# Cross-attention, then a gated feed-forward with quantised activations, over sixteen batches

A Trainium2 kernel in raw Bass, and a series of changes to it. Each change is traced through the code, then its result is given.

Sixteen batches of 128 by 256 stay in `X` while an attention phase and then a feed-forward phase run, each engine following its own instruction list with explicit semaphores. In attention, the tensor engine projects queries, keys and values three batches ahead into PSUM bank `MISC`, computes the scores of the next batch and the transposed scores of the current one, and multiplies by the values. The vector engine takes row maxima, copies `MISC` out and inverts denominators; the scalar engine exponentiates and rounds parts; GpSimd splits the parts, pads values and adds the result to `X`. The sync queue moves the parts through `scratch_parts` into the stacked operands `qstk` and `kstk`, and the maxima rows from `mTs` into `qstk`. Bank `MISC` is shared by projections, values and transposed maxima, so the counts of `s_qkf`, `s_vt` and `s_mTe` decide when it may be rewritten.

## The inputs

The reference program's inputs, by name, type and shape:

~~~text
x: float32 [16, 128, 256]
ctx_2048: float32 [16, 128, 256]
mask_Bx1x2048_fk1: float32 [16, 1, 256]
L0_xattn_Wq: float32 [128, 128]
L0_xattn_bq: float32 [128]
L0_xattn_Wk: float32 [128, 128]
L0_xattn_bk: float32 [128]
L0_xattn_Wv: float32 [128, 128]
L0_xattn_bv: float32 [128]
L0_ffn_w_norm: float32 [256]
L0_ffn_w_gv: float32 [2048, 256]
L0_ffn_w_out: float32 [256, 1024]
~~~

## The kernel

This version passes the check below. Parts that the changes do not touch are left out, as marked.

~~~python
from contextlib import ExitStack
import concourse.bass as bass
from concourse import mybir
F32 = mybir.dt.float32
BF16 = mybir.dt.bfloat16
ALU = mybir.AluOpType
ACT = mybir.ActivationFunctionType
AX = mybir.AxisListType
P = 128
HEADS = 16
HD = 8
STRIPS = 4
SLOTS = HEADS // STRIPS
NEG = 1000000.0
EPS = 1e-5
QB = 127.0
ROUND = 12582912.0
DEPTH = 4
PRODUCT_ROWS = 6 * HD
MASK_ROWS = 6
MAX_ROW = 96
S_ROWS = MAX_ROW
ST_ROWS = 128
STACK_DMAS = 8
SLOT_STEP = P + HD
PAD_V = SLOTS * SLOT_STEP
S_BANK, ST_BANK, O_BANK, MISC = 0, 4, 6, 7
GATE_BANK, VALUE_BANK, UT_BANK, HT_BANK, OUT_BANK = 0, 2, 4, 5, 6
def build(nc, x, ctx_in, mask, wq, bq, wk, bk, wv, bv, w_norm, w_gv, w_out, out):
    B, C, T = x.shape
    D = T
    HID = w_out.shape[1]
    TB = T // P
    GCH = w_gv.shape[0] // P
    OCH = w_out.shape[0] // P
    HCH = HID // P
    KCH = D // P
    HALF = HID // 2
    XC = 4
    BC = B // XC
    assert C == P and T == 2 * P and B == 16 and HALF == 512
    scratch_parts = nc.dram_tensor("scratch_parts", [DEPTH, 6, P, T], BF16, kind="Internal").ap()
    scratch_mask = nc.dram_tensor("scratch_mask", [B, 2 * MASK_ROWS, T], BF16, kind="Internal").ap()
    with ExitStack() as ctx:
        def sb(name, shape, dt=F32, stack=ctx):
            return stack.enter_context(nc.sbuf_tensor(name, shape, dt))
        def sem(name):
            return ctx.enter_context(nc.semaphore(name))
        X = sb("X", [P, B, T])
# ... lines 50 to 76 left out
            def sba(name, shape, dt=F32):
                return sb(name, shape, dt, attn)
# ... lines 79 to 109 left out
            def sbf(name, shape, dt=F32):
                return sb(name, shape, dt, ffn)
# ... lines 112 to 126 left out
        ps = ctx.enter_context(nc.psum_tensor("ps", [P, 8, 512], F32))
# ... lines 128 to 197 left out
        def bank(k, n=512, lo=0):
            return ps[:, k, lo:lo + n]
        block = ctx.enter_context(nc.Block())
        def batch(rnd, r):
            return rnd * DEPTH + r
        def uses(rnd, r):
            return rnd + r // DEPTH
        @block.sync
        def _(sp):
# ... lines 207 to 228 left out
            def write_parts(rnd, r):
                sp.wait_ge(s_lo, batch(rnd, r) + 1)
                if isinstance(rnd, int) and batch(rnd, r) < DEPTH:
                    pass
                else:
                    sp.wait_ge(s_stk[r % DEPTH], uses(rnd, r) * 16 * STACK_DMAS)
                sp.dma_start(scratch_parts[r % DEPTH].rearrange("a p t -> p a t"),
                             parts[:, r % 2]).then_inc(s_scrw[r % 2], 16)
            def load_masks_and_keys(rnd, r):
                buf = r % DEPTH
                b = batch(rnd, r)
                if not (isinstance(rnd, int) and b < DEPTH):
                    sp.wait_ge(s_ST, HEADS * (b - 3) + 1)
                for n, stk in enumerate((qstk, kstk)):
                    rows = scratch_mask[b, n * MASK_ROWS:(n + 1) * MASK_ROWS, :]
                    sp.dma_start(stk[PRODUCT_ROWS:PRODUCT_ROWS + MASK_ROWS, buf],
                                 rows.unsqueeze(1).to_broadcast([MASK_ROWS, HEADS, T])).then_inc(s_stk[buf], 16)
                sp.wait_ge(s_scrw[r % 2], 16 * (2 * rnd + r // 2 + 1))
                load_rows(kstk, buf, 3, 0)
            def load_queries(rnd, r):
                load_rows(qstk, r % DEPTH, 0, 1)
            def load_rows(stk, buf, lo, keep):
                src = scratch_parts[buf].rearrange("a (d g) t -> a d (g t)", d=HD)
                rows = stk[:, buf].rearrange("p g t -> p (g t)")
                at = 0
                for n in (3, 2, 1):
                    first = lo if keep else lo + 3 - n
                    sp.dma_start(rows[at:at + n * HD, :],
                                 src[first:first + n].rearrange("a d x -> (a d) x")).then_inc(s_stk[buf], 16)
                    at += n * HD
            def load_max(rnd, r, h):
                sp.wait_ge(s_mTe, 2 * batch(rnd, r) + h + 1)
                for part in range(2):
                    dst = qstk[MAX_ROW + part:MAX_ROW + part + 1, r % DEPTH, 8 * h:8 * h + 8, :]
                    sp.dma_start(dst.rearrange("p g (k t) -> p (g k) t", k=TB),
                                 mTs[HEADS * part:HEADS * (part + 1), h, :]).then_inc(s_mrow[r % DEPTH][h], 16)
            def merge_slot3(rnd, r):
                sp.wait_ge(s_shuf, batch(rnd, r) + 1)
                for j in range(STRIPS):
                    rows = slice(32 * j + 24, 32 * j + 32)
                    sp.dma_start(numden[rows, 0], numden[rows, 1]).then_inc(s_bl, 16)
            def iteration(rnd, r, first=False, ahead=True, last=False):
                stacks = ahead or r + 2 < DEPTH
                if stacks:
                    load_masks_and_keys(rnd, r + 2)
                load_max(rnd, r, 1)
                if stacks:
                    load_queries(rnd, r + 2)
                if not first:
                    merge_slot3(rnd, r - 1)
                if not last:
                    load_max(rnd, r + 1, 0)
                if ahead:
                    write_parts(rnd, r + 3)
            sp.wait_ge(stack_set, 2)
            write_parts(0, 0)
            load_masks_and_keys(0, 0)
            load_queries(0, 0)
            write_parts(0, 1)
            sp.wait_ge(stack_set, 4)
            load_masks_and_keys(0, 1)
            load_queries(0, 1)
            write_parts(0, 2)
            load_max(0, 0, 0)
            sp.wait_ge(stack_set, 2 * DEPTH)
            iteration(0, 0, first=True)
            with sp.Fori(0, 3) as rnd:
                for r in range(DEPTH):
                    iteration(rnd, r + 1)
# ... lines 298 to 301 left out
            def store(b, par):
                sp.wait_ge(f_o, b + 1)
                sp.dma_start(out[b], fin[:, par, :]).then_inc(f_st[par], 16)
            store(0, 0)
# ... lines 306 to 312 left out
        def _(pool):
# ... lines 314 to 317 left out
            nc.gpsimd.memset(ones[:], 1.0).then_inc(pool_set, 1)
            nc.gpsimd.memset(att[:], 0.0).then_inc(s_x1, 1)
            pool.wait_ge(s_x1, 1)
            nc.gpsimd.memset(roundb[:], ROUND).then_inc(pool_set, 1)
            pool.wait_ge(pool_set, 4)
            nc.gpsimd.tensor_copy(identb[:], ident[:]).then_inc(pool_set, 1)
            for buf in range(DEPTH):
                nc.gpsimd.memset(qstk[:, buf], 0.0).then_inc(stack_set, 1)
                nc.gpsimd.memset(kstk[:, buf], 1.0).then_inc(stack_set, 1)
                if buf == 0:
                    nc.gpsimd.memset(vpad[:], 0.0).then_inc(vpad_set, 1)
                    pool.wait_ge(vpad_set, 1)
                    for q in range(SLOTS):
                        c = q * P + (24 + q if q < SLOTS - 1 else 0)
                        nc.gpsimd.memset(vpad[:, :, :, c:c + 3 * 32 + 1:32], 1.0).then_inc(vpad_set, 1)
            pool.wait_ge(vpad_set, 1 + SLOTS)
            def rest(rnd, r):
                if not (isinstance(rnd, int) and batch(rnd, r) == 0):
                    pool.wait_ge(s_lo, batch(rnd, r))
                pool.wait_ge(s_hi, batch(rnd, r) + 1)
                nc.gpsimd.tensor_tensor(rest_tile[:], qkf[:, r % 2], parts[:, r % 2, 0::5, :],
                                        ALU.subtract).then_inc(s_r1, 1)
            def low(rnd, r):
                pool.wait_ge(s_mid, batch(rnd, r) + 1)
                nc.gpsimd.tensor_tensor(parts[:, r % 2, 2:4, :], rest_tile[:], parts[:, r % 2, 1::3, :],
                                        ALU.subtract).then_inc(s_lo, 1)
            def pad_v(rnd, r):
                b = batch(rnd, r)
                pool.wait_ge(s_vt, b + 1)
                if not (isinstance(rnd, int) and b < DEPTH):
                    pool.wait_ge(s_PV, SLOTS * (b - 3))
                for k in range(TB):
                    diag = vpad[:, r % DEPTH, k].rearrange("p (q c) -> p q c", c=SLOT_STEP)[:, :, 0:P] \
                        .rearrange("p q (j e) -> p q j e", e=32)[:, :, :, 0:HD]
                    nc.gpsimd.tensor_tensor(
                        diag, vtmp[:, k].rearrange("p (j q d) -> p q j d", j=STRIPS, q=SLOTS),
                        smT[:, b, k:k + 1].unsqueeze(2).unsqueeze(3).to_broadcast([P, SLOTS, STRIPS, HD]),
                        ALU.mult).then_inc(s_va, 1)
            def add_attention(rnd, r):
                b = batch(rnd, r)
                pool.wait_ge(s_rec, b + 1)
                nc.gpsimd.tensor_tensor(att[:], numden[:, 0, 0, :], rden[:], ALU.mult).then_inc(s_at, 1)
                pool.wait_ge(s_at, 2 * b + 1)
                nc.gpsimd.tensor_tensor(att[:], att[:], maskB[:, b, :], ALU.mult).then_inc(s_at, 1)
                pool.wait_ge(s_at, 2 * b + 2)
                nc.gpsimd.tensor_tensor(X[:, b, :], X[:, b, :], att[:], ALU.add).then_inc(s_x1, 1)
            def iteration(rnd, r, first=False, ahead=True):
                if ahead:
                    rest(rnd, r + 3)
                if not first:
                    add_attention(rnd, r - 1)
                if ahead:
                    pad_v(rnd, r + 3)
                    low(rnd, r + 3)
# ... lines 372 to 382 left out
            def norm_weight(b, par):
                pool.wait_ge(f_u, b + 1)
                if not (isinstance(b, int) and b < 2):
                    pool.wait_ge(f_hq, b - 1)
                nc.gpsimd.tensor_tensor(hn[:, par, :], hu[:], wnB[:], ALU.mult).then_inc(f_hn, 1)
# ... lines 388 to 394 left out
        def _(act):
            act.wait_ge(root_in, 1)
            nc.scalar.activation(root[:], inv_var[:], ACT.Sqrt).then_inc(act_root, 1)
            def exponential(rnd, r, g):
                b = batch(rnd, r)
                act.wait_ge(s_ST, HEADS * b + g + 1)
                q, j = divmod(g, STRIPS)
                if j == 0 and not (isinstance(rnd, int) and b == 0 and q < 2):
                    act.wait_ge(s_PV, SLOTS * b + q - 1)
                nc.scalar.activation(probs[:, (q % 2) * STRIPS + j, :], bank(ST_BANK + g % 2),
                                     ACT.Exp).then_inc(s_exp, 1)
            def evacuate_o(rnd, r):
                b = batch(rnd, r)
                act.wait_ge(s_PV, SLOTS * (b + 1))
                act.wait_ge(s_x1, b + 1)
                nc.scalar.activation(numden[:, :, 0, :], bank(O_BANK).rearrange("p (a t) -> p a t", a=2),
                                     ACT.Copy).then_inc(s_Oe, 1)
            def high(rnd, r):
                b = batch(rnd, r)
                act.wait_ge(s_qkf, 2 * b + 2)
                if not (isinstance(rnd, int) and b < 2):
                    act.wait_ge(s_scrw[r % 2], 16 * (2 * rnd + (r - 2) // 2 + 1))
                nc.scalar.activation(parts[:, r % 2, 0::5, :], qkf[:, r % 2], ACT.Copy).then_inc(s_hi, 1)
            def middle(rnd, r):
                act.wait_ge(s_r1, batch(rnd, r) + 1)
                nc.scalar.activation(parts[:, r % 2, 1::3, :], rest_tile[:], ACT.Copy).then_inc(s_mid, 1)
            def load_ctx(rnd, r):
                if not (isinstance(rnd, int) and r < DEPTH):
                    act.wait_ge(s_v, batch(rnd, r) - 3)
                act.dma_start(ctxr[:, r % DEPTH, :], ctx_in[batch(rnd, r)]).then_inc(ld_c[r % DEPTH], 16)
            def iteration(rnd, r, first=False, ahead=True):
                if ahead:
                    load_ctx(rnd, r + 3)
                for n in range(HEADS // 2):
                    exponential(rnd, r, 2 * n)
                    exponential(rnd, r, 2 * n + 1)
                    if n == 1 and not first:
                        evacuate_o(rnd, r - 1)
                    if ahead and n == 4:
                        high(rnd, r + 3)
                    if ahead and n == 6:
                        middle(rnd, r + 3)
# ... lines 437 to 445 left out
            evacuate_o(3, 3)
            act.wait_ge(root_in, 2)
            nc.scalar.activation(root[:], inv_var[:], ACT.Sqrt).then_inc(act_root, 1)
            act.wait_ge(root_in, 3)
            nc.scalar.activation(root[:], inv_var[:], ACT.Sqrt).then_inc(act_root, 1)
            def tanh_gate(b, par, hf):
                act.wait_ge(f_gv, 2 * b + hf + 1)
                act.wait_ge(f_hq, b + 1)
                if not (isinstance(b, int) and b == 0):
                    act.wait_ge(f_w1, 2 * (b - 1) + hf + 1)
                nc.scalar.activation(th[:, hf, :], bank(GATE_BANK + hf), ACT.Tanh,
                                     scale=sc[:, par, CH:CH + 1]).then_inc(f_th, 1)
            def evacuate_hT(b, par):
                act.wait_ge(f_hT, b + 1)
                nc.scalar.activation(hT[:, par], bank(HT_BANK, KCH * P // 2).bitcast(BF16)
                                     .rearrange("p (k t) -> p k t", k=KCH), ACT.Copy).then_inc(f_hTe, 1)
            def evacuate_uT(b, par):
                act.wait_ge(f_uT, b + 1)
                nc.scalar.activation(uT[:, par], bank(UT_BANK).bitcast(BF16)
                                     .rearrange("p (k t) -> p k t", k=HCH), ACT.Copy).then_inc(f_uTe, 1)
            def residual(b, par):
                nc.scalar.activation(res[:, par, :], X[:, b, :], ACT.Identity, scale=resid_scale[:, bass.ds(b, 1)],
                                     bias=resid_bias[:, bass.ds(b, 1)]).then_inc(f_res, 1)
            def round_u(b, par):
                act.wait_ge(f_sc, b + 1)
                nc.scalar.activation(ur[:, par, :], wu[:, par, :], ACT.Identity, scale=sc[:, par, QSU:QSU + 1],
                                     bias=roundb[:, 0:1]).then_inc(f_t, 1)
            def ffn_iteration(b, par, first=False, last=False):
                tanh_gate(b, par, 0)
                tanh_gate(b, par, 1)
                if not last:
                    evacuate_hT(b + 1, 1 - par)
                if not first:
                    evacuate_uT(b - 1, 1 - par)
                round_u(b, par)
                residual(b, par)
            act.wait_ge(f_stat, 1)
            evacuate_hT(0, 0)
            ffn_iteration(0, 0, first=True)
            ffn_iteration(1, 1)
            ffn_iteration(2, 0)
            with act.Fori(1, 7) as pair:
                ffn_iteration(pair * 2 + 1, 1)
                ffn_iteration(pair * 2 + 2, 0)
            ffn_iteration(15, 1, last=True)
            evacuate_uT(15, 1)
        @block.vector
        def _(dve):
            steps = [0]
            def link(ins):
                steps[0] += 1
                ins.then_inc(dve_step, 1)
                dve.wait_ge(dve_step, steps[0])
            def moments():
                link(nc.vector.tensor_tensor(mean[:], stats[:, :, 1], stats[:, :, 4], ALU.add))
                link(nc.vector.tensor_scalar(mean[:], mean[:], 0.5, None, ALU.mult))
                link(nc.vector.tensor_tensor(newton[:], stats[:, :, 1], stats[:, :, 4], ALU.subtract))
                link(nc.vector.tensor_tensor(newton[:], newton[:], newton[:], ALU.mult))
                link(nc.vector.tensor_tensor(var[:], stats[:, :, 2], stats[:, :, 5], ALU.add))
                link(nc.vector.tensor_scalar(newton[:], newton[:], 0.25, None, ALU.mult))
                link(nc.vector.scalar_tensor_tensor(out=var[:], in0=var[:], scalar=1.0 / T, in1=newton[:],
                                                    op0=ALU.mult, op1=ALU.add))
            def rsqrt(dst, n):
                nc.vector.reciprocal(inv_var[:], var_eps[:]).then_inc(root_in, 1)
                dve.wait_ge(act_root, n)
                link(nc.vector.tensor_tensor(newton[:], var_eps[:], root[:], ALU.mult))
                link(nc.vector.tensor_tensor(newton[:], newton[:], root[:], ALU.mult))
                link(nc.vector.tensor_scalar(newton[:], newton[:], -0.5, 1.5, ALU.mult, ALU.add))
                link(nc.vector.tensor_tensor(dst[:], newton[:], root[:], ALU.mult))
# ... lines 515 to 523 left out
            for n in range(2):
# ... lines 525 to 528 left out
                nc.vector.tensor_scalar(
                    bperm[0:1, n].rearrange("p (d q j) -> p d q j", d=HD, q=SLOTS),
                    brow[0:1, n].rearrange("p (j q d) -> p d q j", j=STRIPS, q=SLOTS),
                    HD ** -0.5 if n == 0 else 1.0, None, ALU.mult).then_inc(bias_set, 1)
            link(nc.vector.tensor_copy(wT[:, 2], bank(0, P, 2 * P)))
            dve.wait_ge(pe_set, 2)
# ... lines 535 to 574 left out
            def normalise(rnd, r):
                b = batch(rnd, r)
                if not (isinstance(rnd, int) and b < 2):
                    dve.wait_ge(s_qk, b - 1)
                nc.vector.tensor_scalar(xl[:, r % 2, :], X[:, b, :], mean[:, bass.ds(b, 1)], rstd[:, bass.ds(b, 1)],
                                        ALU.subtract, ALU.mult).then_inc(s_xl, 1)
            def evacuate_qk(rnd, r):
                b = batch(rnd, r)
                dve.wait_ge(s_qk, b + 1)
                if not (isinstance(rnd, int) and b < 2):
                    dve.wait_ge(s_lo, b - 1)
                for n in range(2):
                    nc.vector.scalar_tensor_tensor(out=qkf[:, r % 2, n, :], in0=bank(MISC, T, n * T),
                                                   scalar=bcol[:, n:n + 1], in1=maskB[:, b, :],
                                                   op0=ALU.add, op1=ALU.mult).then_inc(s_qkf, 1)
            def evacuate_v(rnd, r):
                b = batch(rnd, r)
                dve.wait_ge(s_v, b + 1)
                if not (isinstance(rnd, int) and b == 0):
                    dve.wait_ge(s_va, 2 * b)
                nc.vector.tensor_tensor(vtmp[:], bank(MISC, TB * P).rearrange("p (k c) -> p k c", k=TB),
                                        bvB[:].unsqueeze(1).to_broadcast([P, TB, P]), ALU.add).then_inc(s_vt, 1)
            def maxima(rnd, r, u):
                dve.wait_ge(s_S, 8 * batch(rnd, r) + u + 1)
                src = ps[:, S_BANK + 2 * (u % 2):S_BANK + 2 * (u % 2) + 2, :]
                nc.vector.tensor_reduce(mneg[:, r % 2, 4 * u:4 * u + 4], src.rearrange("p h (k s) -> p (h k) s", k=TB),
                                        AX.X, ALU.max, negate=True).then_inc(s_max, 1)
            def split_maxima(rnd, r, h):
                b = batch(rnd, r)
                half = mneg[:, r % 2, HEADS * h:HEADS * (h + 1)]
                dve.wait_ge(s_max, 8 * b + 4 * h + 4)
                nc.vector.tensor_copy(m2[:, r % 2, h, 0, :], half).then_inc(s_mh, 1)
                dve.wait_ge(s_mh, 2 * b + h + 1)
                nc.vector.tensor_tensor(m2[:, r % 2, h, 1, :], half, m2[:, r % 2, h, 0, :],
                                        ALU.subtract).then_inc(s_m2, 1)
            def evacuate_mT(rnd, r, h):
                b = batch(rnd, r)
                dve.wait_ge(s_mT, 2 * b + h + 1)
                if not (isinstance(rnd, int) and b == 0):
                    dve.wait_ge(s_mrow[(r - 1) % DEPTH][h], 32 * (uses(rnd, r - 1) + 1))
                nc.vector.tensor_copy(mTs[:, h, :], bank(MISC, P // 2, T)[0:2 * HEADS].bitcast(BF16)).then_inc(s_mTe, 1)
            def spread_denominators(rnd, r):
                rows = [24] * HD + [25] * HD + [26] * HD + [0] * HD
                nc.vector.stream_shuffle(numden[:, :, 1, :], numden[:, :, 0, :], rows).then_inc(s_shuf, 1)
            def invert_denominators(rnd, r):
                b = batch(rnd, r)
                dve.wait_ge(s_bl, 64 * (b + 1))
                dve.wait_ge(s_x1, b + 1)
                nc.vector.reciprocal(rden[:], numden[:, 0, 1, :]).then_inc(s_rec, 1)
            def iteration(rnd, r, first=False, ahead=True, last=False):
                if ahead:
                    normalise(rnd, r + 3)
                if not last:
                    maxima(rnd, r + 1, 0)
                    maxima(rnd, r + 1, 1)
                evacuate_mT(rnd, r, 1)
                if not last:
                    maxima(rnd, r + 1, 2)
                if ahead:
                    evacuate_qk(rnd, r + 3)
                if not first:
                    dve.wait_ge(s_Oe, batch(rnd, r - 1) + 1)
                if not last:
                    maxima(rnd, r + 1, 3)
                    split_maxima(rnd, r + 1, 0)
                if not first:
                    spread_denominators(rnd, r - 1)
                if not last:
                    maxima(rnd, r + 1, 4)
                    evacuate_mT(rnd, r + 1, 0)
                if ahead:
                    evacuate_v(rnd, r + 3)
                if not last:
                    maxima(rnd, r + 1, 5)
                    maxima(rnd, r + 1, 6)
                if not first:
                    invert_denominators(rnd, r - 1)
                if not last:
                    maxima(rnd, r + 1, 7)
                    split_maxima(rnd, r + 1, 1)
            for c in range(XC):
                dve.wait_ge(ld_m[c], 16)
            for b in range(3):
                normalise(0, b)
                evacuate_qk(0, b)
                evacuate_v(0, b)
            for u in range(8):
                maxima(0, 0, u)
                if u == 3:
                    split_maxima(0, 0, 0)
            evacuate_mT(0, 0, 0)
            split_maxima(0, 0, 1)
            iteration(0, 0, first=True)
            with dve.Fori(0, 3) as rnd:
                for r in range(DEPTH):
                    iteration(rnd, r + 1)
            iteration(3, 1, ahead=False)
            iteration(3, 2, ahead=False)
            iteration(3, 3, ahead=False, last=True)
            dve.wait_ge(s_Oe, B)
            spread_denominators(3, 3)
            invert_denominators(3, 3)
            dve.wait_ge(s_x1, B + 1)
            for b in range(B):
                last = nc.vector.bn_stats(stats[:, b, :], X[:, b, :])
# ... lines 680 to 689 left out
            link(nc.vector.tensor_tensor(resid_bias[:], mean[:], rstd[:], ALU.mult))
            nc.vector.tensor_scalar(resid_bias[:], resid_bias[:], -1.0, None, ALU.mult).then_inc(f_stat, 1)
            def centre(b):
                if not (isinstance(b, int) and b == 0):
                    dve.wait_ge(f_hn, b)
                nc.vector.tensor_scalar(hu[:], X[:, b, :], mean[:, bass.ds(b, 1)], scale1[:, bass.ds(b, 1)],
                                        ALU.subtract, ALU.mult).then_inc(f_u, 1)
            CHAIN = 8
# ... lines 698 to 715 left out
            def gate_and_value(b, par, hf):
                dve.wait_ge(f_th, 2 * b + hf + 1)
                nc.vector.scalar_tensor_tensor(out=w1[:, hf, :], in0=th[:, hf, :], scalar=1.0,
                                               in1=bank(GATE_BANK + hf), op0=ALU.add, op1=ALU.mult).then_inc(f_w1, 1)
                dve.wait_ge(f_w1, 2 * b + hf + 1)
                nc.vector.tensor_tensor(wu[:, par, hf * HALF:(hf + 1) * HALF], w1[:, hf, :],
                                        bank(VALUE_BANK + hf), ALU.mult).then_inc(f_w, 1)
# ... lines 723 to 738 left out
            def quantise_u(b, par):
                dve.wait_ge(f_t, b + 1)
                nc.vector.tensor_scalar(uq[:, par, :], ur[:, par, :], ROUND, QB, ALU.subtract, ALU.min).then_inc(f_qu, 1)
            def finish(b, par, stored):
                dve.wait_ge(f_out, b + 1)
                dve.wait_ge(f_res, b + 1)
                if stored is not None:
                    dve.wait_ge(f_st[par], stored)
                nc.vector.scalar_tensor_tensor(out=fin[:, par, :], in0=bank(OUT_BANK, D), scalar=sc[:, par, CO:CO + 1],
                                               in1=res[:, par, :], op0=ALU.mult, op1=ALU.add).then_inc(f_o, 1)
            def ffn_iteration(b, par, stored, first=False, ahead=True):
                base = 6 + CHAIN * b if ahead else 6 + CHAIN * 14 + 5 * (b - 14)
                if ahead:
                    centre(b + 2)
                gate_and_value(b, par, 0)
                gate_and_value(b, par, 1)
                scale_u(b, par, base)
                if ahead:
                    quantise_h(b + 2, par, base + 5)
                quantise_u(b, par)
                if not first:
                    finish(b - 1, 1 - par, stored)
# ... lines 761 to 775 left out
        def _(pe):
            pe.wait_ge(ld_w, 16 * 7)
            pe.wait_ge(pool_set, 5)
            for n in range(3):
                last = nc.tensor.transpose(bank(0, P, n * P), wqkv[:, n, :], ident[:])
            last.then_inc(pe_set, 1)
            for k in range(TB):
                last = nc.tensor.transpose(bank(1, B, k * B), mask16[:, k * P:(k + 1) * P], ident[0:B, 0:B])
            last.then_inc(pe_set, 1)
            pe.wait_ge(bias_set, 2)
            for n in range(2):
                last = nc.tensor.matmul(bank(2, 1, n), bperm[0:1, n, :], ones[0:1, 0:1], start=True, stop=True)
            last.then_inc(pe_set, 1)
            for n in range(2):
                pe.wait_ge(wsum_set, n + 1)
                nc.tensor.matmul(bank(3, 1, n), ones[:], wsum[:, n:n + 1], start=True, stop=True).then_inc(pe_set, 1)
                pe.wait_ge(wq_set, n + 1)
                for g in range(4 if n == 0 else 2):
                    if n or g >= 2:
                        pe.wait_ge(wt_out, 4 * n + g - 1)
                    dst = bank(4 + g % 2).bitcast(BF16).rearrange("p (c t) -> p c t", t=P)
                    for c in range(8):
                        at = ((8 * (g % 2) + c) * KCH + g // 2) * P if n == 0 else ((c % 2) * HCH + 4 * g + c // 2) * P
                        last = nc.tensor.transpose(dst[:, c, :], qraw[:, at:at + P], identb[:])
                    last.then_inc(wt_set, 1)
            def project_qk(rnd, r, out_of_bank):
                b = batch(rnd, r)
                for signal, count in out_of_bank:
                    pe.wait_ge(signal, count)
                pe.wait_ge(s_xl, b + 1)
                pe.wait_ge(ld_c[r % DEPTH], 16 * (uses(rnd, r) + 1))
                nc.tensor.matmul(bank(MISC, T), wT[:, 0], xl[:, r % 2, :], start=True, stop=True)
                nc.tensor.matmul(bank(MISC, T, T), wT[:, 1], ctxr[:, r % DEPTH, :], start=True,
                                 stop=True).then_inc(s_qk, 1)
            def project_v(rnd, r):
                pe.wait_ge(s_qkf, 2 * batch(rnd, r) + 2)
                for k in range(TB):
                    last = nc.tensor.matmul(bank(MISC, P, k * P), ctxr[:, r % DEPTH, k * P:(k + 1) * P], wT[:, 2],
                                            start=True, stop=True)
                last.then_inc(s_v, 1)
            def transpose_maxima(rnd, r, h, out_of_bank):
                pe.wait_ge(s_m2, 2 * batch(rnd, r) + h + 1)
                for signal, count in out_of_bank:
                    pe.wait_ge(signal, count)
                nc.tensor.transpose(bank(MISC, P // 2, T)[0:2 * HEADS].bitcast(BF16),
                                    m2[:, r % 2, h].rearrange("p a g -> p (a g)"), identb[:]).then_inc(s_mT, 1)
            def scores(rnd, r, g):
                b = batch(rnd, r)
                u = g // 2
                if g == 0:
                    pe.wait_ge(s_stk[r % DEPTH], 16 * STACK_DMAS * (uses(rnd, r) + 1))
                if g % 2 == 0 and not (isinstance(rnd, int) and b == 0 and u < 2):
                    pe.wait_ge(s_max, 8 * b + u - 1)
                for k in range(TB):
                    last = nc.tensor.matmul(bank(S_BANK + 2 * (u % 2) + g % 2, T, k * T),
                                            qstk[0:S_ROWS, r % DEPTH, g, k * P:(k + 1) * P],
                                            kstk[0:S_ROWS, r % DEPTH, g, :], start=True, stop=True)
                if g % 2:
                    last.then_inc(s_S, 1)
            def scores_transposed(rnd, r, g):
                b = batch(rnd, r)
                if g % 8 == 0:
                    pe.wait_ge(s_mrow[r % DEPTH][g // 8], 32 * (uses(rnd, r) + 1))
                if not (isinstance(rnd, int) and b == 0 and g < 2):
                    pe.wait_ge(s_exp, HEADS * b + g - 1)
                for k in range(TB):
                    last = nc.tensor.matmul(bank(ST_BANK + g % 2, T, k * T),
                                            kstk[0:ST_ROWS, r % DEPTH, g, k * P:(k + 1) * P],
                                            qstk[0:ST_ROWS, r % DEPTH, g, :], start=True, stop=True)
                last.then_inc(s_ST, 1)
            def values(rnd, r, q):
                b = batch(rnd, r)
                pe.wait_ge(s_exp, HEADS * b + STRIPS * (q + 1))
                if q == 0:
                    pe.wait_ge(s_va, 2 * (b + 1))
                    if not (isinstance(rnd, int) and b == 0):
                        pe.wait_ge(s_Oe, b)
                alone = q == SLOTS - 1
                for k in range(TB):
                    for j in range(STRIPS):
                        last = nc.tensor.matmul(
                            ps[32 * j:32 * j + 32, O_BANK, T * alone:T * alone + T],
                            vpad[:, r % DEPTH, k, q * P + 32 * j:q * P + 32 * j + 32],
                            probs[:, (q % 2) * STRIPS + j, k * T:(k + 1) * T],
                            start=(k == 0 and (q == 0 or alone)), stop=(k == TB - 1 and q >= SLOTS - 2))
                last.then_inc(s_PV, 1)
            def iteration(rnd, r, first=False, ahead=True, last=False):
                b = batch(rnd, r)
                for n in range(HEADS // 2):
                    scores_transposed(rnd, r, 2 * n)
                    if not last:
                        scores(rnd, r + 1, 2 * n)
                    scores_transposed(rnd, r, 2 * n + 1)
                    if not last:
                        scores(rnd, r + 1, 2 * n + 1)
                    if n == 0 and not first:
                        values(rnd, r - 1, SLOTS - 1)
                    if n == 1:
                        transpose_maxima(rnd, r, 1, [(s_mTe, 2 * b + 1)])
                    if n == 2 and ahead:
                        project_qk(rnd, r + 3, [(s_vt, b + 3), (s_mTe, 2 * b + 2)])
                    if n == 3 and ahead:
                        project_v(rnd, r + 3)
                    if n == 4 and not last:
                        transpose_maxima(rnd, r + 1, 0, [(s_mTe, 2 * b + 2)])
                    if n >= 2 and n % 2 == 0:
                        values(rnd, r, n // 2 - 1)
            project_qk(0, 0, [])
            project_v(0, 0)
            for b in (1, 2):
                project_qk(0, b, [(s_vt, b)])
                project_v(0, b)
            for g in range(HEADS):
                scores(0, 0, g)
            transpose_maxima(0, 0, 0, [(s_qkf, 6)])
            iteration(0, 0, first=True)
            with pe.Fori(0, 3) as rnd:
                for r in range(DEPTH):
                    iteration(rnd, r + 1)
            iteration(3, 1, ahead=False)
            iteration(3, 2, ahead=False)
            iteration(3, 3, ahead=False, last=True)
            values(3, 3, SLOTS - 1)
            def transpose_h(b, par):
                pe.wait_ge(f_hq, b + 1)
                dst = bank(HT_BANK, KCH * P // 2).bitcast(BF16).rearrange("p (k t) -> p k t", k=KCH)
                for k in range(KCH):
                    last = nc.tensor.transpose(dst[:, k, :], hq[:, par, k * P:(k + 1) * P], identb[:])
                last.then_inc(f_hT, 1)
            def gate_value(b, par):
                pe.wait_ge(f_hTe, b + 1)
                for hf in range(2):
                    for which in range(2):
                        if not (isinstance(b, int) and b == 0):
                            pe.wait_ge((f_w1, f_w)[which], 2 * (b - 1) + hf + 1)
                        at = (HID if which == 0 else 0) + hf * HALF
                        for k in range(KCH):
                            last = nc.tensor.matmul(bank((GATE_BANK, VALUE_BANK)[which] + hf), hT[:, par, k, :],
                                                    wgvT[:, k, at:at + HALF], start=(k == 0), stop=(k == KCH - 1))
                    last.then_inc(f_gv, 1)
            def transpose_u(b, par):
                pe.wait_ge(f_qu, b + 1)
                if not (isinstance(b, int) and b == 0):
                    pe.wait_ge(f_uTe, b)
                dst = bank(UT_BANK).bitcast(BF16).rearrange("p (k t) -> p k t", k=HCH)
                for k in range(HCH):
                    last = nc.tensor.transpose(dst[:, k, :], uq[:, par, k * P:(k + 1) * P], identb[:])
                last.then_inc(f_uT, 1)
            def down(b, par):
                pe.wait_ge(f_uTe, b + 1)
                if not (isinstance(b, int) and b == 0):
                    pe.wait_ge(f_o, b)
                for k in range(HCH):
                    last = nc.tensor.matmul(bank(OUT_BANK, D), uT[:, par, k, :], woT[:, k, :],
                                            start=(k == 0), stop=(k == HCH - 1))
                last.then_inc(f_out, 1)
            def ffn_iteration(b, par, first=False, last=False):
                gate_value(b, par)
                if not last:
                    transpose_h(b + 1, 1 - par)
                if not first:
                    transpose_u(b - 1, 1 - par)
                    down(b - 1, 1 - par)
            transpose_h(0, 0)
            ffn_iteration(0, 0, first=True)
            ffn_iteration(1, 1)
            ffn_iteration(2, 0)
            with pe.Fori(1, 7) as pair:
                ffn_iteration(pair * 2 + 1, 1)
                ffn_iteration(pair * 2 + 2, 0)
            ffn_iteration(15, 1, last=True)
            transpose_u(15, 1)
            down(15, 1)
_INS = ['x', 'ctx_2048', 'mask_Bx1x2048_fk1', 'L0_xattn_Wq', 'L0_xattn_bq', 'L0_xattn_Wk', 'L0_xattn_bk',
        'L0_xattn_Wv', 'L0_xattn_bv', 'L0_ffn_w_norm', 'L0_ffn_w_gv', 'L0_ffn_w_out']
def kernel(**inputs):
    import numpy as _np
    import concourse.bacc as _bacc
    from concourse import mybir as _mybir
    from concourse.bass_utils import run_bass_kernel_spmd as _run
    nc = _bacc.Bacc("TRN2", target_bir_lowering=False, num_devices=1)
    arrays, args = {}, []
    for name in _INS:
        a = _np.ascontiguousarray(inputs[name])
        arrays[f"in_{name}"] = a
        args.append(nc.dram_tensor(f"in_{name}", a.shape, _mybir.dt.from_np(a.dtype), kind="ExternalInput").ap())
    shape = inputs['x'].shape
    args.append(nc.dram_tensor("out_0", shape, F32, kind="ExternalOutput").ap())
# ... lines 964 to 967 left out
~~~

## The check

Each version is built for the chip and then run in the instruction-level simulator with its race detector on. The run must end, and the outputs must be finite and agree with the reference within bounds. A version can fail by a data race (a PSUM bank conflict among them), a semaphore race, a deadlock, NaN or inf, wrong values, a read of memory that it has not written, or a refusal by the build. The simulator fills memory that was never written with NaN and refuses most reads of bytes that still belong to an earlier tile.

## Change 1, to the kernel above

~~~diff
--- before.py
+++ after.py
@@ -269,10 +269,9 @@
                     sp.dma_start(numden[rows, 0], numden[rows, 1]).then_inc(s_bl, 16)
             def iteration(rnd, r, first=False, ahead=True, last=False):
                 stacks = ahead or r + 2 < DEPTH
+                load_max(rnd, r, 1)
                 if stacks:
                     load_masks_and_keys(rnd, r + 2)
-                load_max(rnd, r, 1)
-                if stacks:
                     load_queries(rnd, r + 2)
                 if not first:
                     merge_slot3(rnd, r - 1)
@@ -612,7 +611,7 @@
                 dve.wait_ge(s_mT, 2 * b + h + 1)
                 if not (isinstance(rnd, int) and b == 0):
                     dve.wait_ge(s_mrow[(r - 1) % DEPTH][h], 32 * (uses(rnd, r - 1) + 1))
-                nc.vector.tensor_copy(mTs[:, h, :], bank(MISC, P // 2, T)[0:2 * HEADS].bitcast(BF16)).then_inc(s_mTe, 1)
+                nc.vector.tensor_copy(mTs[:, h, :], bank(MISC, P // 2)[0:2 * HEADS].bitcast(BF16)).then_inc(s_mTe, 1)
             def spread_denominators(rnd, r):
                 rows = [24] * HD + [25] * HD + [26] * HD + [0] * HD
                 nc.vector.stream_shuffle(numden[:, :, 1, :], numden[:, :, 0, :], rows).then_inc(s_shuf, 1)
@@ -630,23 +629,22 @@
                 evacuate_mT(rnd, r, 1)
                 if not last:
                     maxima(rnd, r + 1, 2)
-                if ahead:
-                    evacuate_qk(rnd, r + 3)
                 if not first:
                     dve.wait_ge(s_Oe, batch(rnd, r - 1) + 1)
                 if not last:
                     maxima(rnd, r + 1, 3)
                     split_maxima(rnd, r + 1, 0)
+                if ahead:
+                    evacuate_qk(rnd, r + 3)
                 if not first:
                     spread_denominators(rnd, r - 1)
                 if not last:
                     maxima(rnd, r + 1, 4)
+                    maxima(rnd, r + 1, 5)
                     evacuate_mT(rnd, r + 1, 0)
+                    maxima(rnd, r + 1, 6)
                 if ahead:
                     evacuate_v(rnd, r + 3)
-                if not last:
-                    maxima(rnd, r + 1, 5)
-                    maxima(rnd, r + 1, 6)
                 if not first:
                     invert_denominators(rnd, r - 1)
                 if not last:
@@ -798,26 +796,25 @@
                         at = ((8 * (g % 2) + c) * KCH + g // 2) * P if n == 0 else ((c % 2) * HCH + 4 * g + c // 2) * P
                         last = nc.tensor.transpose(dst[:, c, :], qraw[:, at:at + P], identb[:])
                     last.then_inc(wt_set, 1)
-            def project_qk(rnd, r, out_of_bank):
-                b = batch(rnd, r)
-                for signal, count in out_of_bank:
-                    pe.wait_ge(signal, count)
+            def project_qk(rnd, r, misc, count):
+                b = batch(rnd, r)
+                if misc is not None:
+                    pe.wait_ge(misc, count)
                 pe.wait_ge(s_xl, b + 1)
                 pe.wait_ge(ld_c[r % DEPTH], 16 * (uses(rnd, r) + 1))
                 nc.tensor.matmul(bank(MISC, T), wT[:, 0], xl[:, r % 2, :], start=True, stop=True)
                 nc.tensor.matmul(bank(MISC, T, T), wT[:, 1], ctxr[:, r % DEPTH, :], start=True,
                                  stop=True).then_inc(s_qk, 1)
-            def project_v(rnd, r):
-                pe.wait_ge(s_qkf, 2 * batch(rnd, r) + 2)
+            def project_v(rnd, r, misc, count):
+                pe.wait_ge(misc, count)
                 for k in range(TB):
                     last = nc.tensor.matmul(bank(MISC, P, k * P), ctxr[:, r % DEPTH, k * P:(k + 1) * P], wT[:, 2],
                                             start=True, stop=True)
                 last.then_inc(s_v, 1)
-            def transpose_maxima(rnd, r, h, out_of_bank):
+            def transpose_maxima(rnd, r, h, misc, count):
                 pe.wait_ge(s_m2, 2 * batch(rnd, r) + h + 1)
-                for signal, count in out_of_bank:
-                    pe.wait_ge(signal, count)
-                nc.tensor.transpose(bank(MISC, P // 2, T)[0:2 * HEADS].bitcast(BF16),
+                pe.wait_ge(misc, count)
+                nc.tensor.transpose(bank(MISC, P // 2)[0:2 * HEADS].bitcast(BF16),
                                     m2[:, r % 2, h].rearrange("p a g -> p (a g)"), identb[:]).then_inc(s_mT, 1)
             def scores(rnd, r, g):
                 b = batch(rnd, r)
@@ -871,23 +868,23 @@
                     if n == 0 and not first:
                         values(rnd, r - 1, SLOTS - 1)
                     if n == 1:
-                        transpose_maxima(rnd, r, 1, [(s_mTe, 2 * b + 1)])
-                    if n == 2 and ahead:
-                        project_qk(rnd, r + 3, [(s_vt, b + 3), (s_mTe, 2 * b + 2)])
+                        transpose_maxima(rnd, r, 1, *((s_vt, b + 3) if ahead or r == 1 else (s_mTe, 2 * b + 1)))
                     if n == 3 and ahead:
-                        project_v(rnd, r + 3)
-                    if n == 4 and not last:
-                        transpose_maxima(rnd, r + 1, 0, [(s_mTe, 2 * b + 2)])
+                        project_qk(rnd, r + 3, s_mTe, 2 * b + 2)
+                    if n == 5 and not last:
+                        transpose_maxima(rnd, r + 1, 0, *((s_qkf, 2 * b + 8) if ahead else (s_mTe, 2 * b + 2)))
+                    if n == 6 and ahead:
+                        project_v(rnd, r + 3, s_mTe, 2 * b + 3)
                     if n >= 2 and n % 2 == 0:
                         values(rnd, r, n // 2 - 1)
-            project_qk(0, 0, [])
-            project_v(0, 0)
+            project_qk(0, 0, None, 0)
+            project_v(0, 0, s_qkf, 2)
             for b in (1, 2):
-                project_qk(0, b, [(s_vt, b)])
-                project_v(0, b)
+                project_qk(0, b, s_vt, b)
+                project_v(0, b, s_qkf, 2 * b + 2)
             for g in range(HEADS):
                 scores(0, 0, g)
-            transpose_maxima(0, 0, 0, [(s_qkf, 6)])
+            transpose_maxima(0, 0, 0, s_vt, 3)
             iteration(0, 0, first=True)
             with pe.Fori(0, 3) as rnd:
                 for r in range(DEPTH):
~~~

The transposed maxima move to column 0 of bank `MISC`, and the projections, transposes, evacuations and `load_max` are reordered, with at most one bank wait before each write to `MISC`. Two things are to be checked: whether each write to `MISC` follows the last read of the columns it replaces, and whether the new orders on the tensor, vector and sync queues leave no cycle of waits through `s_mTe`, `s_qkf` and `s_vt`.

For batch b the tensor queue writes `MISC` in this order: `transpose_maxima` (b, 1), `project_qk` of b+3, `transpose_maxima` (b+1, 0), `project_v` of b+3. The first waits for `s_vt` at b+3, so values through b+2 are out; the earlier `s_mrow` wait at head 0 implies `s_mTe` 2b+1. The second waits for `s_mTe` 2b+2, the third for `s_qkf` 2b+8 (two per batch through b+3), the fourth for `s_mTe` 2b+3. Batch 13 waits for `s_vt` 16 and then `s_mTe` 28; later transposes wait for the evacuation just before. Each write follows the last read.

Of the row maxima, scores at step u need those through `maxima` u-2, and the `s_vt` b+3 of step 1 comes from an `evacuate_v` before this iteration. The vector queue runs `evacuate_mT` (b, 1) before `maxima` 2, serving step 3; `evacuate_qk` before `maxima` 4, serving step 5; and `evacuate_mT` (b+1, 0) before `maxima` 6 and `evacuate_v`, serving `project_v` at step 6. On sync, `load_max` (b, 1) needs only the early evacuation, and `merge_slot3` needs `spread_denominators`, which precedes `evacuate_mT` (b+1, 0). No wait points backwards.

Verdict: it passes the check.

Result: the version passed the check.

## Change 2, on top of change 1

~~~diff
--- before.py
+++ after.py
@@ -805,8 +805,8 @@
                 nc.tensor.matmul(bank(MISC, T), wT[:, 0], xl[:, r % 2, :], start=True, stop=True)
                 nc.tensor.matmul(bank(MISC, T, T), wT[:, 1], ctxr[:, r % DEPTH, :], start=True,
                                  stop=True).then_inc(s_qk, 1)
-            def project_v(rnd, r, misc, count):
-                pe.wait_ge(misc, count)
+            def project_v(rnd, r):
+                pe.wait_ge(s_qkf, 2 * batch(rnd, r) + 2)
                 for k in range(TB):
                     last = nc.tensor.matmul(bank(MISC, P, k * P), ctxr[:, r % DEPTH, k * P:(k + 1) * P], wT[:, 2],
                                             start=True, stop=True)
@@ -814,7 +814,7 @@
             def transpose_maxima(rnd, r, h, misc, count):
                 pe.wait_ge(s_m2, 2 * batch(rnd, r) + h + 1)
                 pe.wait_ge(misc, count)
-                nc.tensor.transpose(bank(MISC, P // 2)[0:2 * HEADS].bitcast(BF16),
+                nc.tensor.transpose(ps[0:2 * HEADS, MISC, 0:P // 2].bitcast(BF16),
                                     m2[:, r % 2, h].rearrange("p a g -> p (a g)"), identb[:]).then_inc(s_mT, 1)
             def scores(rnd, r, g):
                 b = batch(rnd, r)
@@ -865,23 +865,26 @@
                     scores_transposed(rnd, r, 2 * n + 1)
                     if not last:
                         scores(rnd, r + 1, 2 * n + 1)
-                    if n == 0 and not first:
-                        values(rnd, r - 1, SLOTS - 1)
-                    if n == 1:
-                        transpose_maxima(rnd, r, 1, *((s_vt, b + 3) if ahead or r == 1 else (s_mTe, 2 * b + 1)))
-                    if n == 3 and ahead:
+                    if n == 0:
+                        if not first:
+                            values(rnd, r - 1, SLOTS - 1)
+                        transpose_maxima(rnd, r, 1, s_mTe, 2 * b + 1)
+                    elif n % 2 == 0:
+                        values(rnd, r, n // 2 - 1)
+                    if n == 2 and ahead:
                         project_qk(rnd, r + 3, s_mTe, 2 * b + 2)
-                    if n == 5 and not last:
-                        transpose_maxima(rnd, r + 1, 0, *((s_qkf, 2 * b + 8) if ahead else (s_mTe, 2 * b + 2)))
-                    if n == 6 and ahead:
-                        project_v(rnd, r + 3, s_mTe, 2 * b + 3)
-                    if n >= 2 and n % 2 == 0:
-                        values(rnd, r, n // 2 - 1)
+                    if n == 4 and ahead:
+                        project_v(rnd, r + 3)
+                    if n == 6 and not last:
+                        if ahead:
+                            transpose_maxima(rnd, r + 1, 0, s_vt, b + 4)
+                        else:
+                            transpose_maxima(rnd, r + 1, 0, s_mTe, 2 * b + 2)
             project_qk(0, 0, None, 0)
-            project_v(0, 0, s_qkf, 2)
+            project_v(0, 0)
             for b in (1, 2):
                 project_qk(0, b, s_vt, b)
-                project_v(0, b, s_qkf, 2 * b + 2)
+                project_v(0, b)
             for g in range(HEADS):
                 scores(0, 0, g)
             transpose_maxima(0, 0, 0, s_vt, 3)
@@ -935,9 +938,7 @@
                     down(b - 1, 1 - par)
             transpose_h(0, 0)
             ffn_iteration(0, 0, first=True)
-            ffn_iteration(1, 1)
-            ffn_iteration(2, 0)
-            with pe.Fori(1, 7) as pair:
+            with pe.Fori(0, 7) as pair:
                 ffn_iteration(pair * 2 + 1, 1)
                 ffn_iteration(pair * 2 + 2, 0)
             ffn_iteration(15, 1, last=True)
~~~

The tensor queue places `transpose_maxima`, `project_qk` and `project_v` at other steps with other waits, and its feed-forward loop starts at pair 0. Two things are to be checked: whether `s_vt` can reach `b + 4` before the vector queue needs the `s_mT` increment of the transpose waiting for it, and whether `gate_value`, `transpose_u` and `down` keep correct counts with batches 1 and 2 looped.

The three `evacuate_v` calls before the loop leave `s_vt` at 3. `transpose_maxima` has run for batch 0, halves 0 and 1, so `s_mT` is 2. At `n == 6` of the first iteration the tensor queue meets `transpose_maxima(rnd, r + 1, 0, s_vt, b + 4)` and waits for `s_vt` 4. The fourth increment belongs to `evacuate_v(rnd, r + 3)`, whose input is ready, since `project_v` ran at step 4.

The vector queue, however, runs `maxima` 4 and 5, then `evacuate_mT(rnd, r + 1, 0)`, `maxima` 6, and only then `evacuate_v`. For batch 1 that `evacuate_mT` waits for `s_mT` 2 * 1 + 0 + 1 = 3, which the parked transpose alone would give. The circle is closed: `s_mT` 3 needs `s_vt` 4, and `s_vt` 4 stands behind `s_mT` 3. `load_max` (`s_mTe` 3) and `pad_v` (`s_vt` 4) park behind it.

In the feed-forward loop, pairs 0 to 6 give batches 1 to 14. `gate_value` of batch 1 asks the same counts, and `transpose_u` and `down` of batch 0 wait for 0, already met. Those counts hold but are never reached.

Verdict: it deadlocks.

Result: the version deadlocked.

~~~text
DeadlockException: Deadlock detected!
simulate(): machine quiescent with 28 timeline(s) still parked — deadlock:
  core 0 I-120: parked on SemWait { wait: SyncWait { sync_type: semaphore, id: 151, ant_name: Some("max_evacuated"), wait_mode: sem_ge_imm, wait_value: Some(3), wait_reg: None }, receive_overhead_ns: 0 }
  core 0 I-1684: parked on SemWait { wait: SyncWait { sync_type: semaphore, id: 150, ant_name: Some("max_transposed"), wait_mode: sem_ge_imm, wait_value: Some(3), wait_reg: None }, receive_overhead_ns: 11 }
  core 0 I-2862: parked on DeviceAcquire { device: Engine { engine: PE, component: WAIT_STAGE }, role: OTHER, parts: DeviceParts { mask: 65535, mode: 0 } }
[cut]
~~~

## Change 3, on top of change 1

~~~diff
--- before.py
+++ after.py
@@ -481,9 +481,7 @@
             act.wait_ge(f_stat, 1)
             evacuate_hT(0, 0)
             ffn_iteration(0, 0, first=True)
-            ffn_iteration(1, 1)
-            ffn_iteration(2, 0)
-            with act.Fori(1, 7) as pair:
+            with act.Fori(0, 7) as pair:
                 ffn_iteration(pair * 2 + 1, 1)
                 ffn_iteration(pair * 2 + 2, 0)
             ffn_iteration(15, 1, last=True)
@@ -611,22 +609,26 @@
                 dve.wait_ge(s_mT, 2 * b + h + 1)
                 if not (isinstance(rnd, int) and b == 0):
                     dve.wait_ge(s_mrow[(r - 1) % DEPTH][h], 32 * (uses(rnd, r - 1) + 1))
-                nc.vector.tensor_copy(mTs[:, h, :], bank(MISC, P // 2)[0:2 * HEADS].bitcast(BF16)).then_inc(s_mTe, 1)
+                nc.vector.tensor_copy(mTs[:, h, :], ps[0:2 * HEADS, MISC, 0:P // 2].bitcast(BF16)).then_inc(s_mTe, 1)
             def spread_denominators(rnd, r):
                 rows = [24] * HD + [25] * HD + [26] * HD + [0] * HD
                 nc.vector.stream_shuffle(numden[:, :, 1, :], numden[:, :, 0, :], rows).then_inc(s_shuf, 1)
             def invert_denominators(rnd, r):
                 b = batch(rnd, r)
                 dve.wait_ge(s_bl, 64 * (b + 1))
-                dve.wait_ge(s_x1, b + 1)
+                if not (isinstance(rnd, int) and b == 0):
+                    dve.wait_ge(s_x1, b)
                 nc.vector.reciprocal(rden[:], numden[:, 0, 1, :]).then_inc(s_rec, 1)
             def iteration(rnd, r, first=False, ahead=True, last=False):
                 if ahead:
                     normalise(rnd, r + 3)
                 if not last:
                     maxima(rnd, r + 1, 0)
+                evacuate_mT(rnd, r, 1)
+                if not last:
                     maxima(rnd, r + 1, 1)
-                evacuate_mT(rnd, r, 1)
+                if not first:
+                    dve.wait_ge(s_Oe, batch(rnd, r - 1) + 1)
                 if not last:
                     maxima(rnd, r + 1, 2)
                 if not first:
~~~

`invert_denominators` waits for a lower count of `s_x1`, the vector `iteration` takes `evacuate_mT` and an `s_Oe` wait earlier, and the scalar feed-forward loop starts at pair 0. Two things are to be checked: whether `add_attention` has finished reading `rden` before `reciprocal` rewrites it, and whether the earlier `s_Oe` wait can be met without any `maxima` queued behind it.

The memset of `att` makes `s_x1` 1, and each `add_attention` adds 1 in its third instruction, so `add_attention` of b-1 brings it to b+1. `invert_denominators` of b now asks directly only for b. Before it, though, the vector queue passes `s_Oe` at b+1, raised by `evacuate_o` of b after `act.wait_ge(s_x1, b + 1)`. That third instruction waits on `s_at`, behind the multiply that reads `rden`, so `reciprocal` finds `rden` free. For batch 15, `dve.wait_ge(s_Oe, B)` gives the same chain.

In the iteration of batch b, the early wait asks `s_Oe` for b. `evacuate_o` of b-1 follows exponentials 0 to 3, fed by tensor steps 0 and 1. The scores in those steps wait for `s_max` 8b+7 and 8b+8, which are `maxima` 6 and 7 of batch b from the preceding iteration. `values(rnd, r - 1, SLOTS - 1)` at step 0 supplies `s_PV` 4b, and `s_x1` b comes from the memset of `att` for b = 1 and from `add_attention` of b-2, behind an earlier inversion, after that. No `maxima` behind the wait is needed. The earlier `evacuate_mT` needs the step 1 transpose, behind the same scores. The scalar loop's pairs 0 to 6 cover batches 1 to 14 with equal counts.

Verdict: it passes the check.

Result: the version passed the check.

## Change 4, on top of change 1

~~~diff
--- before.py
+++ after.py
@@ -463,10 +463,14 @@
                 nc.scalar.activation(uT[:, par], bank(UT_BANK).bitcast(BF16)
                                      .rearrange("p (k t) -> p k t", k=HCH), ACT.Copy).then_inc(f_uTe, 1)
             def residual(b, par):
+                if not (isinstance(b, int) and b < 2):
+                    act.wait_ge(f_o, b - 1)
                 nc.scalar.activation(res[:, par, :], X[:, b, :], ACT.Identity, scale=resid_scale[:, bass.ds(b, 1)],
                                      bias=resid_bias[:, bass.ds(b, 1)]).then_inc(f_res, 1)
             def round_u(b, par):
                 act.wait_ge(f_sc, b + 1)
+                if not (isinstance(b, int) and b < 2):
+                    act.wait_ge(f_qu, b - 1)
                 nc.scalar.activation(ur[:, par, :], wu[:, par, :], ACT.Identity, scale=sc[:, par, QSU:QSU + 1],
                                      bias=roundb[:, 0:1]).then_inc(f_t, 1)
             def ffn_iteration(b, par, first=False, last=False):
@@ -476,8 +480,8 @@
                     evacuate_hT(b + 1, 1 - par)
                 if not first:
                     evacuate_uT(b - 1, 1 - par)
+                residual(b, par)
                 round_u(b, par)
-                residual(b, par)
             act.wait_ge(f_stat, 1)
             evacuate_hT(0, 0)
             ffn_iteration(0, 0, first=True)
~~~

`residual` and `round_u` each gain a wait, on `f_o` and `f_qu`, from batch 2 on, and `residual` now runs before `round_u`. Two things are to be checked: whether `f_o` can reach `b - 1` without work queued behind `residual(b)` on the scalar engine, and whether the two counts cover the last reads by `finish` and `quantise_u` of the `res` and `ur` halves being rewritten.

On reaching `residual(b, par)` the scalar queue has passed `evacuate_uT(b - 1, 1 - par)`, which waits for `f_uT` at b. `transpose_u` of b-1 gave that count after `f_qu` reached b, so `quantise_u` of b-1 has run, and the next vector call is `finish` of b-2, which makes `f_o` b-1. It needs `f_out` b-1: `down` of b-2 precedes that transpose on the tensor queue, and the Trainium skill, page "TensorE: Matmul & The Clock Gate", says matmuls complete in program order. It needs `f_res` b-1, given by `residual` of b-2, earlier on the scalar queue. Its `f_st[par]` comes from `store`, whose wait is on `f_o`. Nothing behind `residual(b, par)` is required.

`finish` raises `f_o` once per batch, so b-1 covers batches 0 to b-2. `res` has two halves, and the half rewritten for b was last read by `finish` of b-2. `quantise_u` raises `f_qu` once per batch, and b-1 covers b-2, the last reader of that half of `ur`. Batches 0 and 1 fill fresh halves and skip both waits. `round_u` now follows `residual`, and `finish` of b-2 needs neither call of batch b.

Verdict: it passes the check.

Result: the version passed the check.
